# A change to a kernel

A Trainium2 kernel in Tile. Each change is traced through the code before it is run; then its result is given, and at the end why.

## The inputs

The reference program's inputs, by name, type and shape:

~~~text
x: float32 [32, 128, 512]
cond_1024: float32 [32, 512]
L0_cond_ln_g: float32 [512]
L0_cond_ln_b: float32 [512]
L0_cond_Wg: float32 [512, 512]
L0_cond_bg: float32 [512]
L0_cond_Wb: float32 [512, 512]
L0_cond_bb: float32 [512]
L0_cond_Wqkv: float32 [1536, 512]
L0_cond_bqkv: float32 [1536]
L0_cond_Wp: float32 [512, 512]
L0_cond_bp: float32 [512]
L0_cond_W1: float32 [2048, 512]
L0_cond_b1: float32 [2048]
L0_cond_W2: float32 [512, 2048]
L0_cond_b2: float32 [512]
L1_cond_norm1_w: float32 [512]
L1_cond_film1_w: float32 [512, 1024]
L1_cond_film1_b: float32 [1024]
L1_cond_q_w: float32 [512, 512]
L1_cond_q_b: float32 [512]
L1_cond_k_w: float32 [512, 512]
L1_cond_k_b: float32 [512]
L1_cond_v_w: float32 [512, 512]
L1_cond_v_b: float32 [512]
L1_cond_proj_w: float32 [512, 512]
L1_cond_proj_b: float32 [512]
L1_cond_norm2_w: float32 [512]
L1_cond_film2_w: float32 [512, 1024]
L1_cond_film2_b: float32 [1024]
L1_cond_mlp_w1: float32 [512, 2048]
L1_cond_mlp_b1: float32 [2048]
L1_cond_mlp_w2: float32 [2048, 512]
L1_cond_mlp_b2: float32 [512]
~~~

## The kernel

This version passes the check below.

~~~python
from contextlib import ExitStack
import concourse.bass as bass
import concourse.tile as tile
from concourse import mybir
from concourse.bass import ts
from concourse.masks import make_identity
from concourse._compat import with_exitstack
FP = mybir.dt.float32
FR = mybir.dt.float32r
AF = mybir.ActivationFunctionType
ALU = mybir.AluOpType
AX = mybir.AxisListType
B, N, D = 32, 128, 512
P = 128
KC = D // P
HEADS, HD = 16, 32
F = 4 * D
FC = F // P
G = 4
NG = B // G
EPS_LN = 1e-5
EPS_RMS = 1e-6
ISD = float(D) ** -0.5
C_BQ0, C_BK0, C_BV0, C_BK1, C_BV1, C_B1 = range(0, 24, 4)
NCOLS = C_B1 + FC
(R_BG, R_LNG, R_LNB, R_BB, R_SC1, R_SH1, R_N1, R_SC2, R_SH2, R_N2,
 R_BP0, R_BP1, R_B2, R_BQ1) = range(14)
PARTS = ((0, 0), (0, 1), (1, 0))
@with_exitstack
def cond_seq_kernel(ctx: ExitStack, tc, x, condT, wcond, w0, w1, wk1, wm1, wm2, cols, rows, out):
    nc = tc.nc
    ctx.enter_context(nc.allow_non_contiguous_dma(reason="broadcast rows"))
    const = ctx.enter_context(tc.tile_pool(name="const", bufs=1))
    big = ctx.enter_context(tc.tile_pool(name="big", bufs=19))
    dp = ctx.enter_context(tc.tile_pool(name="dp", bufs=6))
    pp = ctx.enter_context(tc.tile_pool(name="pp", bufs=8))
    lp = ctx.enter_context(tc.tile_pool(name="lp", bufs=7))
    sm = ctx.enter_context(tc.tile_pool(name="sm", bufs=4))
    dram = ctx.enter_context(tc.tile_pool(name="dram", bufs=1, space=bass.MemoryType.DRAM))
    ps_mm = ctx.enter_context(tc.tile_pool(name="ps_mm", bufs=2, space=bass.MemoryType.PSUM))
    ps_s = ctx.enter_context(tc.tile_pool(name="ps_s", bufs=2, space=bass.MemoryType.PSUM))
    ps_e = ctx.enter_context(tc.tile_pool(name="ps_e", bufs=4, space=bass.MemoryType.PSUM))
    def mm_tile(name):
        return ps_mm.tile([P, D], FP, tag="mm", name=name)
    def s_tile(name):
        return ps_s.tile([P, D], FP, tag="s", name=name)
    def e_bank(name):
        return ps_e.tile([P, D], FP, tag="e", name=name)
    def w_tile(name, dt=FR, shape=(P, KC, D)):
        return big.tile(list(shape), dt, tag="w", name=name)
    def d_tile(name, dt=FR, shape=(P, 2, D)):
        return dp.tile(list(shape), dt, tag="d", name=name)
    def p_tile(name, dt=FP, shape=(P, D)):
        return pp.tile(list(shape), dt, tag="p", name=name)
    def l_tile(name, dt=FP, shape=(P, D)):
        return lp.tile(list(shape), dt, tag="l", name=name)
    def r_tile(name):
        return const.tile([P, D], FP, tag="row", bufs=3, name=name)
    def chunks(t, n=KC):
        return t.rearrange("p (c f) -> p c f", c=n)
    def load(t, src, by=None):
        (by or nc.sync).dma_start(out=t, in_=src)
        return t
    def row_of(r, n=P, make=p_tile):
        t = make(f"row{r}")
        load(t[:n], rows[r].partition_broadcast(n))
        return t
    ident = const.tile([P, P], FP, name="ident")
    make_identity(nc, ident)
    nc.scalar.preload_act_table_set("natural_log_exp_and_others")
    neghalf = const.tile([P, 1], FP, name="neghalf")
    nc.gpsimd.memset(neghalf, -0.5)
    ones = const.tile([P, P], FP, name="ones")
    nc.gpsimd.memset(ones, 1.0)
    col = load(const.tile([P, NCOLS], FP, name="col"), cols)
    cT = load(const.tile([P, KC, B], FP, name="cT"), condT)
    pick = const.tile([P, G, P], FR, name="pick")
    rootd = const.tile([P, HD], FP, name="rootd")
    nc.vector.memset(rootd, float(D) ** 0.5)
    nmx = [const.tile([P, 4, 32], FP, name=f"nmx{j}") for j in range(2)]
    for t in nmx:
        nc.gpsimd.memset(t, 0.0)
    def split_sb(pair, sl, src, eng=None):
        hi, lo = (t[sl] for t in pair)
        nc.vector.tensor_copy(hi, src)
        (eng or nc.gpsimd).tensor_tensor(lo, src, hi.bitcast(FP), ALU.subtract)
    def split_ps(pair, sl, ps):
        hi, lo = (t[sl] for t in pair)
        nc.scalar.copy(hi, ps)
        nc.vector.tensor_tensor(lo, ps, hi.bitcast(FP), ALU.subtract)
    def w_pair(name):
        return w_tile(f"{name}h"), w_tile(f"{name}l")
    def d_pair(name):
        t = d_tile(name)
        return t[:, 0], t[:, 1]
    def load_split(name, src):
        pair = w_pair(name)
        for k in range(KC):
            st = load(p_tile(f"{name}s{k}"), src[:, k])
            split_sb(pair, (slice(None), k), st, nc.vector if k % 2 else nc.gpsimd)
        return pair
    def split_w(pair, raw, k, eng):
        hi, lo = (t[:, k] for t in pair)
        nc.scalar.copy(hi, raw[:, k])
        eng.tensor_tensor(lo, raw[:, k], hi.bitcast(FP), ALU.subtract)
    def sub(pair, *sl):
        return tuple(t[(slice(None), *sl)] for t in pair)
    def mm3(make, terms, done=None):
        calls = [(a[pa], b[pb]) for a, b in terms for pa, pb in PARTS]
        n = len(calls)
        st = {}
        def call(j):
            if j == 0:
                st["ps"] = make()
            nc.tensor.matmul(st["ps"], *calls[j], start=(j == 0), stop=(j == n - 1))
            if j == n - 1 and done:
                done(st["ps"])
        return [lambda j=j: call(j) for j in range(n)]
    def blocks(stream, n):
        def block(j):
            for call in stream[j : j + n]:
                call()
        return [lambda j=j: block(j) for j in range(0, len(stream), n)]
    def run(*streams):
        order = sorted(
            ((j + 0.5) / len(s), i, j) for i, s in enumerate(streams) for j in range(len(s))
        )
        for _, i, j in order:
            streams[i][j]()
    mod = [dram.tile([B, 2, D], FP, name=f"mod{j}") for j in range(2)]
    def cond_l0(wc, rows4, sel4):
        ps, psg = mm_tile("psc"), mm_tile("pscg")
        for q in (0, 96):
            nc.tensor.matmul(ps[q : q + B], sel4[:, q : q + 32], rows4, start=True, stop=False)
        nc.tensor.matmul(psg[:64], sel4[:, 32:96], rows4, start=True, stop=True)
        lng, lnb, a, b = (p_tile(f"c{nm}")[:B] for nm in ("lng", "lnb", "a", "b"))
        nc.scalar.copy(lng, psg[:B])
        nc.scalar.copy(lnb, psg[32 : 32 + B])
        yield
        for k in range(KC):
            for j, q in enumerate((0, 96)):
                nc.tensor.matmul(
                    ps[q : q + B], cT[:, k, :], wc[k // 2][:, 2 * j + k % 2],
                    start=False, stop=(k == KC - 1),
                )
        nc.scalar.copy(b, ps[96 : 96 + B])
        pairs = d_tile("cs")
        def parts(j, t):
            nc.sync.dma_start(out=mod[0][:, j], in_=t)
            nc.vector.tensor_copy(pairs[:B, j], t)
            nc.vector.tensor_tensor(
                pairs[32 : 32 + B, j], t, pairs[:B, j].bitcast(FP), ALU.subtract
            )
        nc.vector.tensor_tensor(a, ps[:B], lng, ALU.mult)
        parts(0, a)
        yield [pairs[: 2 * B, 0]]
        nc.vector.tensor_tensor(lnb, ps[:B], lnb, ALU.mult)
        nc.vector.tensor_tensor(b, b, lnb, ALU.add)
        parts(1, b)
        yield [pairs[: 2 * B, 1]]
    def cond_w(j):
        return load(w_tile(f"wc{j}", FP), wcond[:, j])
    def cond_layer(i, r_sc, r_sh, r_n):
        ws = [cond_w(2 + 2 * i + j) for j in range(2)]
        a = p_tile(f"ca{i}")
        for j, r in enumerate((r_sc, r_sh)):
            load(a[32 * j : 32 * j + 32], rows[r].partition_broadcast(32))
        n = row_of(r_n, B)[:B]
        def work():
            ps = mm_tile(f"psc{i}")
            for k in range(KC):
                for j in range(2):
                    nc.tensor.matmul(
                        ps[32 * j : 32 * j + 32], cT[:, k, :], ws[j][:, k],
                        start=(k == 0), stop=(k == KC - 1),
                    )
            nc.vector.tensor_tensor(a[: 2 * B], ps[: 2 * B], a[: 2 * B], ALU.add)
            nc.vector.scalar_tensor_tensor(a[:B], a[:B], 1.0, n, ALU.add, ALU.mult)
            if i == 1:
                turning.append(a)
                return
            for j in range(2):
                nc.sync.dma_start(out=mod[1 + i][:, j], in_=a[32 * j : 32 * j + 32])
        return work
    mod2d = dram.tile([P, KC, 2 * B], FP, name="mod2d")
    turning = []
    def cond_turn():
        (a,) = turning
        ps, t = s_tile("pscT"), p_tile("caT")
        for c in range(KC):
            nc.tensor.transpose(
                ps[:, ts(c, 2 * B)], a[: 2 * B, ts(c, P)], ident[: 2 * B, : 2 * B]
            )
        n = 2 * B * KC
        nc.scalar.copy(t[:, :n], ps[:, :n])
        nc.sync.dma_start(out=mod2d.rearrange("p c b -> p (c b)"), in_=t[:, :n])
    def mod_rows(layer, b):
        t = d_tile(f"mod{layer}_{b}", FP)
        load(
            t.rearrange("p a d -> p (a d)"),
            mod[layer][b].rearrange("a d -> (a d)").partition_broadcast(P),
        )
        return t[:, 0], t[:, 1]
    xs = [[x[ts(b, P), :] for b in range(B)]]
    for n in range(2):
        xs.append([dram.tile([P, D], FP, name=f"xs{n}_{b}") for b in range(B)])
    def load_x(layer, b, tag="x"):
        return load(l_tile(f"{tag}{layer}_{b}"), xs[layer][b])
    def stats_of(name, t, kind):
        st = sm.tile([P, 6], FP, tag="st", name=f"st{name}")
        nc.vector.bn_stats(st, t)
        mv = sm.tile([P, 2], FP, tag="mv", name=f"mv{name}")
        nc.vector.bn_aggr(mv, st)
        v = sm.tile([P, 1], FP, tag="v", name=f"v{name}")
        if kind == "ln":
            nc.vector.tensor_scalar(v, mv[:, 1:2], EPS_LN, None, ALU.add)
        else:
            nc.vector.scalar_tensor_tensor(
                v, mv[:, 0:1], mv[:, 0:1], mv[:, 1:2], ALU.mult, ALU.add
            )
            nc.vector.tensor_scalar(v, v, EPS_RMS, None, ALU.add)
        r = sm.tile([P, 1], FP, tag="r", name=f"r{name}")
        nc.gpsimd.tensor_tensor(r, v, neghalf, ALU.pow)
        return mv[:, 0:1], r
    hs = {}
    def spread(name, parts, b, sel):
        ps = mm_tile(name)
        nc.tensor.matmul(ps, sel[:, b], parts, start=True, stop=True)
        return ps
    class Prep:
        def __init__(self, layer, b, X=None, modulation=None):
            self.layer, self.b, self.name = layer, b, f"n{layer}_{b}"
            self.X = load_x(layer, b) if X is None else X
            self.sc, self.sh = modulation or mod_rows(layer, b)
            if layer == 1 and b % G == 0:
                us1[b // G] = sm.tile([P, G], FP, tag="us", name=f"us{self.name}")
        def stats(self):
            self.m, self.r = stats_of(self.name, self.X, "rms" if self.layer else "ln")
        def first(self):
            self.stats()
            self.scaled()
        def scaled(self):
            m = self.m
            self.h = p_tile(f"h{self.name}")
            if self.layer == 0:
                nc.vector.scalar_tensor_tensor(
                    self.h, self.X, m, self.sc, ALU.subtract, ALU.mult
                )
        def second(self):
            h, r = self.h, self.r
            if self.layer == 0:
                nc.vector.scalar_tensor_tensor(h, h, r, self.sh, ALU.mult, ALU.add)
                return
            nc.vector.scalar_tensor_tensor(h, self.X, r, self.sc, ALU.mult, ALU.mult)
            nc.gpsimd.tensor_tensor(h, h, self.sh, ALU.add)
        def third(self):
            if self.layer != 1:
                return
            g, i = divmod(self.b, G)
            nc.vector.scalar_tensor_tensor(
                self.X, self.h, 1.0, wu, ALU.mult, ALU.mult, accum_out=us1[g][:, i : i + 1]
            )
        def rest(self):
            g, i = divmod(self.b, G)
            if i == 0:
                hs[self.layer, g] = (
                    w_pair(self.name),
                    w_tile(f"{self.name}f", FP) if self.layer == 1 else None,
                )
            pair, full = hs[self.layer, g]
            ps = s_tile(f"pst{self.name}")
            for c in range(KC):
                nc.tensor.transpose(ps[:, ts(c, P)], self.h[:, ts(c, P)], ident)
            sl = (slice(None), slice(None), ts(i, P))
            if self.layer == 1:
                hi, lo = (t[sl] for t in pair)
                nc.scalar.copy(full[sl], chunks(ps))
                nc.scalar.copy(hi, chunks(ps))
                nc.gpsimd.tensor_tensor(lo, full[sl], hi.bitcast(FP), ALU.subtract)
            else:
                split_ps(pair, sl, chunks(ps))
    us1 = {}
    def prep(*a):
        p = Prep(*a)
        p.first()
        p.second()
        p.third()
        return p.rest
    row0 = r_tile("row0")
    wu = r_tile("wu")
    row1 = r_tile("row1")
    W0 = {}
    qk, vs, es, os_, mT = {}, {}, {}, {}, {}
    def weighted(name, w, o):
        acc = p_tile(name)
        nc.vector.tensor_scalar(acc, w[0], col[:, o : o + 1], None, ALU.mult)
        for k in range(1, KC):
            nc.vector.scalar_tensor_tensor(
                acc, w[k], col[:, o + k : o + k + 1], acc, ALU.mult, ALU.add
            )
        return acc
    def over_rows(name, acc):
        ps = mm_tile(name)
        nc.tensor.matmul(ps, ones, acc, start=True, stop=True)
        return ps
    def l0_row(got):
        acc, bp = got
        nc.vector.scalar_tensor_tensor(
            row0, over_rows("psrow0", acc), ISD, bp, ALU.mult, ALU.add
        )
    def values0(b):
        g, i = divmod(b, G)
        hT = hs[0, g][0]
        def done(ps):
            if i == 0:
                vs[g] = w_tile(f"v{g}", FP)
            nc.scalar.copy(vs[g][:, i], ps)
        return mm3(
            lambda: mm_tile(f"psv{b}"),
            [(sub(hT, k, ts(i, P)), sub(W0["v"], k)) for k in range(KC)],
            done,
        )
    def qk0(s):
        g, c = divmod(s, KC)
        hT = hs[0, g][0]
        qk[s] = d_tile(f"qk{s}", FP)
        streams = []
        for a, (nm, bias) in enumerate((("q", C_BQ0), ("k", C_BK0))):
            def done(ps, a=a, bias=bias):
                nc.scalar.activation(
                    qk[s][:, a], ps, AF.Identity, bias=col[:, bias + c : bias + c + 1], scale=1.0
                )
            streams.append(mm3(
                lambda nm=nm: mm_tile(f"ps{nm}{s}"),
                [(sub(W0[nm], k, ts(c, P)), sub(hT, k)) for k in range(KC)],
                done,
            ))
        return streams
    def energies(s):
        banks = [e_bank(f"pse{s}_{r}") for r in range(4)]
        q, k = qk[s][:, 0], qk[s][:, 1]
        def call(i, r):
            nc.tensor.matmul(
                banks[r][:, ts(i, P)],
                q[32 * r : 32 * r + 32, ts(i, P)],
                k[32 * r : 32 * r + 32, ts(i, P)],
                start=True, stop=True,
            )
        run([lambda i=i, r=r: call(i, r) for i in range(G) for r in range(4)])
        t = nmx[s % 2]
        nm = sm.tile([P, 4, G], FP, tag="nm", name=f"nm{s}")
        for r in range(4):
            nc.vector.tensor_reduce(nm[:, r], chunks(banks[r]), AX.X, ALU.max, negate=True)
        nc.vector.tensor_copy(t[:, :, :G].bitcast(FR), nm)
        nc.vector.tensor_tensor(t[:, :, G : 2 * G], nm, t[:, :, :G], ALU.subtract)
    def maxima(s):
        ps = e_bank(f"psm{s}")[:, :P]
        nc.tensor.transpose(ps, nmx[s % 2].rearrange("p r j -> p (r j)"), ident)
        mT[s] = sm.tile([P, P], FR, tag="mT", name=f"mT{s}", bufs=2)
        nc.scalar.copy(mT[s], ps)
    def exponentials(s):
        banks = [e_bank(f"pst{s}_{r}") for r in range(4)]
        q, k = qk[s][:, 0], qk[s][:, 1]
        for i in range(G):
            for r in range(4):
                rr = slice(32 * r, 32 * r + 32)
                nc.tensor.matmul(
                    banks[r][:, ts(i, P)], pick[rr, i], mT[s][rr], start=True, stop=False
                )
            for r in range(4):
                rr = slice(32 * r, 32 * r + 32)
                nc.tensor.matmul(
                    banks[r][:, ts(i, P)], k[rr, ts(i, P)], q[rr, ts(i, P)],
                    start=False, stop=True,
                )
        es[s] = []
        for r in range(4):
            e = p_tile(f"e{s}_{r}")
            nc.scalar.activation(e, banks[r], AF.Exp)
            es[s].append(e)
    def heads_out(s):
        g, c = divmod(s, KC)
        e, v = es.pop(s), vs[g]
        if c == 0:
            os_[g] = w_pair(f"o{g}")
        pso, pss = s_tile(f"pso{s}"), s_tile(f"pss{s}")
        for i in range(G):
            for r in range(4):
                rr = slice(32 * r, 32 * r + 32)
                nc.tensor.matmul(
                    pso[rr, ts(i, P)], v[:, i, 32 * (4 * c + r) : 32 * (4 * c + r) + 32],
                    e[r][:, ts(i, P)], start=True, stop=True,
                )
        for r in range(4):
            nc.tensor.matmul(
                pss[32 * r : 32 * r + 32], rootd, e[r], start=True, stop=True
            )
        w = p_tile(f"rs{s}")
        nc.scalar.activation(w, pss, AF.Ln)
        nc.scalar.activation(w, w, AF.Exp, scale=-1.0)
        nc.vector.tensor_tensor(pss, pss, w, ALU.mult)
        nc.vector.tensor_tensor(w, pso, w, ALU.mult)
        nc.vector.scalar_tensor_tensor(w, pss, 2.0, w, ALU.subtract, ALU.mult, reverse0=True)
        hi, lo = (t[:, c] for t in os_[g])
        nc.scalar.copy(hi, w)
        nc.gpsimd.tensor_tensor(lo, w, hi.bitcast(FP), ALU.subtract)
    class End:
        def __init__(self, b, late=False):
            self.b = b
            self.X = load_x(0, b, "xe")
            if not late:
                self.sc, self.sh = mod_rows(0, b)
        def bias(self):
            nc.gpsimd.tensor_tensor(self.X, self.X, row0, ALU.add)
        def stream(self):
            g, i = divmod(self.b, G)
            def done(ps):
                self.ps = ps
            return mm3(
                lambda: mm_tile(f"psp{self.b}"),
                [(sub(os_[g], k, ts(i, P)), sub(W0["p"], k)) for k in range(KC)],
                done,
            )
        def add(self):
            nc.vector.tensor_tensor(self.X, self.ps, self.X, ALU.add)
        def put_off(self):
            self.held = dram.tile([P, D], FP, name=f"held{self.b}")
            nc.sync.dma_start(out=self.held, in_=self.X)
        def take_up(self):
            self.X = load(l_tile(f"xl{self.b}"), self.held)
            self.sc, self.sh = mod_rows(0, self.b)
        def first(self):
            X = self.X
            m, self.r = stats_of(f"e{self.b}", X, "ln")
            self.t = p_tile(f"te{self.b}")
            nc.vector.scalar_tensor_tensor(self.t, X, m, self.sc, ALU.subtract, ALU.mult)
            nc.gpsimd.tensor_tensor(X, X, self.sh, ALU.add)
        def second(self):
            X = self.X
            nc.vector.scalar_tensor_tensor(X, self.t, self.r, X, ALU.mult, ALU.add)
            nc.sync.dma_start(out=xs[1][self.b], in_=X)
    cq = const.tile([P, KC], FP, name="cq")
    W1 = {}
    def l1_wu(acc):
        nc.scalar.copy(wu, over_rows("pswu", acc))
    w1d = [dram.tile([P, KC, D], FP, name=f"w1dm{q}") for q in "hl"]
    def l1_m(a, bb):
        banks = [e_bank(f"psm{c}") for c in range(KC)]
        def call(k, c):
            nc.tensor.matmul(
                banks[c], a[k][:, ts(c, P)], bb[k], start=(k == 0), stop=(k == KC - 1)
            )
        def done(c):
            pair = d_pair(f"w1m{c}")
            split_ps(pair, (slice(None),), banks[c])
            for t, q in zip(pair, w1d):
                nc.sync.dma_start(out=q[:, c], in_=t.bitcast(FP))
        return [lambda k=k, c=c: call(k, c) for k in range(KC) for c in range(KC)], done
    def l1_load():
        W1["m"] = w_pair("w1m")
        for t, q in zip(W1["m"], w1d):
            load(t.bitcast(FP), q)
    def l1_vp(a, bb, c):
        if c == 0:
            W1["vp"] = w_pair("w1vp")
        ps = mm_tile(f"psvp{c}")
        for k in range(KC):
            nc.tensor.matmul(ps, a[:, k], bb[k], start=(k == 0), stop=(k == KC - 1))
        split_ps(W1["vp"], (slice(None), c), ps)
    def l1_cq(c):
        w, bq = load(p_tile(f"wk{c}"), wk1[:, c]), row_of(R_BQ1)
        def work():
            nc.vector.scalar_tensor_tensor(
                w, w, 1.0, bq, ALU.mult, ALU.mult, accum_out=cq[:, c : c + 1]
            )
        return work
    def l1_row(got):
        acc, bp = got
        nc.vector.tensor_tensor(row1, over_rows("psrow1", acc), bp, ALU.add)
    Ts, V1, S1 = {}, {}, {}
    def keys1(g):
        hT = hs[1, g][0]
        Ts[g] = w_tile(f"T{g}", FP)
        calls = []
        for c in range(KC):
            def done(ps, c=c):
                nc.scalar.activation(
                    Ts[g][:, c], ps, AF.Identity, bias=cq[:, c : c + 1], scale=1.0
                )
            calls.append(mm3(
                lambda c=c: (e_bank if g or c else mm_tile)(f"psT{g}_{c}"),
                [(sub(W1["m"], k, ts(c, P)), sub(hT, k)) for k in range(KC)],
                done,
            ))
        return calls
    def values1(g):
        hT = hs[1, g][0]
        calls = []
        for i in range(G):
            def done(ps, i=i):
                if i % 2 == 0:
                    V1[g, "t"] = w_tile(f"V{g}_{i}", FR, (P, 2, 2, D))
                t = V1[g, "t"]
                V1[g, i] = t[:, i % 2, 0], t[:, i % 2, 1]
                split_ps(V1[g, i], (slice(None),), ps)
            calls.append(mm3(
                lambda i=i: mm_tile(f"psV{g}_{i}"),
                [(sub(hT, k, ts(i, P)), sub(W1["vp"], k)) for k in range(KC)],
                done,
            ))
        return calls
    def scores1(g):
        full = hs[1, g][1]
        ps = e_bank(f"pss{g}")
        S1[g] = ps
        def call(i, c):
            nc.tensor.matmul(
                ps[:, ts(i, P)], Ts[g][:, c, ts(i, P)], full[:, c, ts(i, P)],
                start=(c == 0), stop=(c == KC - 1),
            )
        return [lambda i=i, c=c: call(i, c) for i in range(G) for c in range(KC)]
    def softmax1(g):
        ps, us = S1[g], us1[g]
        nm = sm.tile([P, G], FP, tag="nm", name=f"nm1_{g}")
        nc.vector.tensor_reduce(nm, chunks(ps), AX.X, ALU.max)
        nc.vector.tensor_tensor(nm, nm, us, ALU.add)
        nc.vector.tensor_tensor(nm, us, nm, ALU.subtract)
        nc.vector.tensor_scalar(nm, nm, ISD, None, ALU.mult)
        total = sm.tile([P, G], FP, tag="total", name=f"total1_{g}")
        e = p_tile(f"e1_{g}")
        for i in range(G):
            nc.scalar.activation(
                e[:, ts(i, P)], ps[:, ts(i, P)], AF.Exp,
                bias=nm[:, i : i + 1], scale=ISD, accum_out=total[:, i : i + 1],
            )
        S1[g] = e, total
    def divided1(g):
        e, total = S1[g]
        inv = sm.tile([P, G], FP, tag="inv", name=f"inv1_{g}")
        nc.vector.reciprocal(inv, total)
        nc.vector.tensor_tensor(
            chunks(e), chunks(e), inv[:, :, None].to_broadcast([P, G, P]), ALU.mult
        )
        S1[g] = e
    def turn1(g):
        e = S1[g]
        pst = s_tile(f"psaT{g}")
        for i in range(G):
            nc.tensor.transpose(pst[:, ts(i, P)], e[:, ts(i, P)], ident)
        aT = d_pair(f"aT{g}")
        split_ps(aT, (slice(None),), pst)
        S1[g] = aT
    class Out:
        def __init__(self, b):
            self.b = b
            self.X = load_x(1, b, "xe")
        def bias(self):
            nc.gpsimd.tensor_tensor(self.X, self.X, row1, ALU.add)
        def stream(self):
            X = self.X
            g, i = divmod(self.b, G)
            def done(ps):
                nc.vector.tensor_tensor(X, ps, X, ALU.add)
                nc.sync.dma_start(out=xs[2][self.b], in_=X)
            return mm3(
                lambda: e_bank(f"pso1_{self.b}"), [(sub(S1[g], ts(i, P)), V1[g, i])], done
            )
    NA, FH, NP = 7, FC // 2, NG // 2
    C_A11, C_A12, C_S2, C_S3, C_A22, C_S1, C_S4 = range(NA)
    ad = dram.tile([FH, 2, P, NA * 2 * P], FP, name="ad")
    hTd = [dram.tile([P, KC, P], FP, name=f"hTd{b}") for b in range(B)]
    wb, At, Bt, ud = {}, {}, {}, {}
    class Weights:
        SLOTS = ((C_A11, 0), (C_A12, 1), (C_A22, 3), (C_S1, 3), (C_S3, 2), (C_S2, 0), (C_S4, 1))
        SUMS = {
            1: ((3, 2, 3, ALU.add),),
            2: ((2, 0, 2, ALU.subtract), (0, 3, 0, ALU.subtract)),
            3: ((1, 1, 0, ALU.subtract),),
        }
        TURNS = ((0, 1), (2,), (3,), (4, 5), (6,))
        def __init__(self, n):
            self.n = n
            self.q, self.k = divmod(n, 2)
            self.t = w_tile(f"wm{n}", FP)
            for j in range(2):
                load(self.t[:, 2 * j : 2 * j + 2], wm1[:, self.q + 2 * j, self.k :: 2])
        def heads(self, j):
            self.his = []
            for u in self.TURNS[j]:
                c, slot = self.SLOTS[u]
                hi = l_tile(f"wmh{self.n}{c}", FR)
                nc.scalar.copy(hi, self.t[:, slot])
                self.put(c, 0, hi)
                self.his.append((c, slot, hi))
        def tails(self, j):
            for c, slot, hi in self.his:
                lo = l_tile(f"wml{self.n}{c}", FR)
                nc.gpsimd.tensor_tensor(lo, self.t[:, slot], hi.bitcast(FP), ALU.subtract)
                self.put(c, 1, lo)
            for o, a, b, op in self.SUMS.get(j, ()):
                nc.gpsimd.tensor_tensor(self.t[:, o], self.t[:, a], self.t[:, b], op)
        def put(self, c, part, t):
            dst = ad[4 * self.q : 4 * self.q + 4, part, :, (2 * c + self.k) * P : (2 * c + self.k + 1) * P]
            nc.sync.dma_start(
                out=dst.rearrange("f p j -> p f j"), in_=chunks(t.bitcast(FP))
            )
    def a_load(n, h):
        t = w_tile(f"A{n}{'hl'[h]}").rearrange("p c f -> p (c f)")[:, : NA * 2 * P]
        load(t.bitcast(FP), ad[n % FH, h])
        At.setdefault(n, []).append(t.rearrange("p (c k f) -> p c k f", c=NA, k=2))
    class Tokens:
        def __init__(self, b):
            self.b, self.X = b, load_x(2, b)
        def first(self):
            _, r = stats_of(f"n2_{self.b}", self.X, "rms")
            self.h = p_tile(f"h2_{self.b}")
            nc.vector.tensor_scalar(self.h, self.X, r, None, ALU.mult)
        def rest(self):
            b = self.b
            ps, t = s_tile(f"pst2_{b}"), l_tile(f"hT2_{b}")
            for c in range(KC):
                nc.tensor.transpose(ps[:, ts(c, P)], self.h[:, ts(c, P)], ident)
            for c in range(KC):
                o = 2 * B * c + b
                nc.scalar.activation(
                    t[:, ts(c, P)], ps[:, ts(c, P)], AF.Identity,
                    bias=mod2[:, o + B : o + B + 1], scale=mod2[:, o : o + 1],
                )
            nc.sync.dma_start(out=hTd[b], in_=chunks(t))
    class Columns:
        def __init__(self, n, i):
            self.n, self.i = n, i
            self.r = [
                load(p_tile(f"hT{n}_{i}{j}", FP, (P, KC, P)), hTd[2 * G * n + G * j + i])
                for j in range(2)
            ]
        def work(self):
            n, i = self.n, self.i
            if i == 0:
                Bt[n] = [w_pair(f"B{n}{nm}") for nm in "xuv"]
                t = w_tile(f"B{n}y")
                Bt[n].append((t[:, :2], t[:, 2:]))
            r1, r2 = self.r
            t = d_tile(f"T{n}_{i}", FP, (P, 2 * KC, P))
            nc.vector.tensor_tensor(t[:, 0:2], r2[:, :2], r1[:, :2], ALU.subtract)
            nc.vector.tensor_tensor(t[:, 2:4], r2[:, 2:], r2[:, :2], ALU.subtract)
            nc.vector.tensor_tensor(t[:, 4:6], r2[:, 2:], t[:, 0:2], ALU.subtract)
            nc.vector.tensor_tensor(t[:, 6:8], t[:, 4:6], r1[:, 2:], ALU.subtract)
            for pair, src, eng in zip(
                Bt[n],
                (r1, t[:, :4], t[:, 4:], r2[:, 2:]),
                (nc.gpsimd, nc.gpsimd, nc.vector, nc.vector),
            ):
                hi, lo = (p[:, :, ts(i, P)] for p in pair)
                nc.scalar.copy(hi, src)
                eng.tensor_tensor(lo, src, hi.bitcast(FP), ALU.subtract)
    def hidden(n, fp):
        x, u, v, y = Bt[n]
        A = At.pop(n * FH + fp)
        cols_of = {C_A11: (x, 0), C_A12: (x, 2), C_S2: (v, 0), C_S3: (u, 2), C_A22: (v, 2), C_S1: (u, 0), C_S4: (y, 0)}
        t, late = {}, []
        def gelu(nm, half, f):
            nc.scalar.activation(
                t[nm], t[nm], AF.Gelu, bias=col[:, C_B1 + f : C_B1 + f + 1], scale=1.0
            )
            if half:
                ud[n, f] = dram.tile([P, D], FP, name=f"ud{n}_{f}")
                nc.sync.dma_start(out=ud[n, f], in_=t[nm])
                return
            us[f] = whole_u(n, 0, f, t[nm], late)
        def done(c, ps):
            if c == C_A11:
                t["a"] = p_tile(f"ca{n}_{fp}")
                nc.scalar.copy(t["a"], ps)
            elif c == C_A12:
                t["11"] = p_tile(f"c11{n}_{fp}")
                nc.vector.tensor_tensor(t["11"], ps, t["a"], ALU.add)
                gelu("11", 0, fp)
            elif c == C_S2:
                nc.vector.tensor_tensor(t["a"], ps, t["a"], ALU.add)
            elif c == C_S3:
                t["b"] = p_tile(f"cb{n}_{fp}")
                nc.vector.tensor_tensor(t["b"], ps, t["a"], ALU.add)
                late.pop()()
            elif c == C_A22:
                t["21"] = p_tile(f"c21{n}_{fp}")
                nc.vector.tensor_tensor(t["21"], t["b"], ps, ALU.subtract)
                gelu("21", 0, fp + FH)
            elif c == C_S1:
                nc.vector.tensor_tensor(t["a"], ps, t["a"], ALU.add)
                nc.vector.tensor_tensor(t["b"], ps, t["b"], ALU.add)
                gelu("b", 1, fp + FH)
            else:
                nc.vector.tensor_tensor(t["a"], ps, t["a"], ALU.add)
                late.pop()()
                gelu("a", 1, fp)
        us = {}
        products = [
            mm3(
                lambda c=c: (s_tile if c % 2 else mm_tile)(f"psh{n}_{fp}{c}"),
                [
                    (tuple(a[:, c, k] for a in A), sub(cols_of[c][0], cols_of[c][1] + k))
                    for k in range(2)
                ],
                lambda ps, c=c: done(c, ps),
            )
            for c in range(NA)
        ]
        return products, us
    def whole_u(n, half, f, t, late):
        pair = d_pair(f"u{n}{half}_{f}s")
        nc.scalar.copy(pair[0], t)
        late.append(
            lambda: nc.vector.tensor_tensor(pair[1], t, pair[0].bitcast(FP), ALU.subtract)
        )
        return pair
    def weighted_u(accs, f, u, first, last):
        def call(i, j):
            pa, pb = PARTS[j]
            nc.tensor.matmul(
                accs[i], u[pa][:, ts(i, P)], wb[f // 4][pb][:, f % 4, :],
                start=(first and j == 0), stop=(last and j == len(PARTS) - 1),
            )
        return [lambda i=i, j=j: call(i, j) for i in range(G) for j in range(len(PARTS))]
    class Sums:
        def __init__(self, h):
            self.h = h
            self.X = [load_x(2, h * G + i, "xe") for i in range(G)]
        def bias(self):
            for X in self.X:
                nc.gpsimd.tensor_tensor(X, X, row2, ALU.add)
        def end(self, accs):
            for i, X in enumerate(self.X):
                nc.vector.tensor_tensor(X, accs[i], X, ALU.add)
                nc.sync.dma_start(out=out[ts(self.h * G + i, P), :], in_=X)
    def banks(h):
        return [e_bank(f"acc{h}_{i}") for i in range(G)]
    def wb_piece(f):
        q, k = divmod(f, 4)
        if k == 0:
            wb[q] = w_pair(f"w2b{q}")
        st = load(p_tile(f"w2b{f}s"), wm2[:, q, k])
        split_sb(wb[q], (slice(None), k), st)
    def layer2(n, started=None):
        state = {"prep": None}
        last = n + 1 == NP
        us, accs, late = {}, None, []
        def hook(fp, j):
            b = 2 * G * (n + 1) + fp
            if not last:
                if j == 0:
                    state["prep"] = Tokens(b)
                if j == 2:
                    state["prep"].first()
                if j == 5:
                    state["prep"].rest()
            if n == 0 and fp + 1 < FH and j in (1, 4):
                wb_piece(fp + 1 + (FH if j == 4 else 0))
            if fp == FH - 1 and j == 2:
                state["sums"] = Sums(2 * n)
            if fp == FH - 1 and j == 6:
                state["sums"].bias()
        for fp in range(FH):
            if fp == 0 and started:
                us.update(started)
                for j in range(NA):
                    hook(fp, j)
            else:
                products, u = hidden(n, fp)
                w2 = []
                if fp:
                    accs = accs or banks(2 * n)
                    for f in (fp - 1, fp - 1 + FH):
                        w2 += weighted_u(accs, f, us.pop(f), f == 0, False)
                for j in range(NA):
                    run(products[j])
                    run(w2[j * len(w2) // NA : (j + 1) * len(w2) // NA])
                    hook(fp, j)
                us.update(u)
            for h in range(2):
                if n * FH + fp + 2 < NP * FH:
                    a_load(n * FH + fp + 2, h)
        def take(f):
            if f < FC:
                raw_u[f] = load(p_tile(f"ur{n}_{f}"), ud[n, f])
        def split(f):
            if f < FC:
                us2[f] = whole_u(n, 1, f, raw_u.pop(f), late)
                late.pop()()
        raw_u, us2 = {}, {}
        for f in range(3):
            take(f)
        split(0)
        for f in (FH - 1, FC - 1):
            run(weighted_u(accs, f, us.pop(f), False, f == FC - 1))
        state["sums"].end(accs)
        accs = banks(2 * n + 1)
        columns = {}
        for f in range(FC):
            take(f + 3)
            split(f + 1)
            i, q = divmod(f - 1, 3)
            if not last and 0 <= i < G and q == 0:
                columns[i] = Columns(n + 1, i)
            if not last and 0 <= i < G and q == 2:
                columns[i].work()
            if f == 11:
                state["sums"] = Sums(2 * n + 1)
            if f == 14:
                state["sums"].bias()
            run(weighted_u(accs, f, us2.pop(f), f == 0, f == FC - 1))
        state["sums"].end(accs)
    STEPS = KC * NG
    ENGINES = mybir.EngineType
    ordered = {ENGINES.PE, ENGINES.DVE, ENGINES.Activation, ENGINES.Pool}
    def by_chunk(tiles, j):
        return [tiles[k // 2][:, 2 * j + k % 2] for k in range(KC)]
    def load_two(name, src):
        tiles = [w_tile(f"{name}{h}", FP) for h in range(2)]
        for k in range(KC):
            dst = tiles[k // 2].rearrange("p (j k) d -> p j k d", j=2)[:, :, k % 2]
            load(dst, src[:, :2, k])
        return tiles
    raw, L1 = {}, {}
    with tc.manual_schedule(engines=ordered):
        rows4 = p_tile("rows4")[:4]
        load(rows4, rows[R_BG : R_BB + 1])
        w1r = load_two("w1r", w1)
        l1a, l1b = (by_chunk(w1r, j) for j in range(2))
        wc = load_two("wc", wcond)
        X0 = [load_x(0, i) for i in range(G)]
        sel4 = p_tile("sel4")[:4, :P]
        nc.vector.tensor_copy(
            sel4.rearrange("p (r j) -> p r j", r=4), ident[:4, :4, None].to_broadcast([4, 4, 32])
        )
        sel = p_tile("sel", FR, (P, G, P))[: 2 * B]
        for j in range(2):
            nc.vector.tensor_copy(
                sel[32 * j : 32 * j + B],
                ident[32 * j : 32 * j + B, 32 * j : 32 * j + G, None].to_broadcast([B, G, P]),
            )
        cond = cond_l0(wc, rows4, sel4)
        next(cond)
        product, product_end = l1_m(l1a, l1b)
        run(product[:8])
        for r in range(4):
            rows_r = slice(32 * r, 32 * r + 32)
            nc.vector.tensor_tensor(
                pick[rows_r],
                ident[rows_r, 32 * r : 32 * r + G, None].to_broadcast([32, G, P]),
                ident[rows_r, 32 * r + G : 32 * r + 2 * G, None].to_broadcast([32, G, P]),
                ALU.add,
            )
        preps = [Prep(0, i, X0[i], (None, None)) for i in range(G)]
        parts = next(cond)
        for nm, j in (("q", 0), ("k", 1), ("v", 2)):
            raw[nm] = load(w_tile(f"w0r{nm}", FP), w0[:, j], nc.scalar)
        preps[0].stats()
        parts += next(cond)
        preps[1].stats()
        W0.update({nm: w_pair(f"w0{nm}") for nm in "qk"})
        for i, p in enumerate(preps):
            p.sc, p.sh = (spread(f"spread{i}{j}", parts[j], i, sel) for j in range(2))
            p.scaled()
            p.second()
            if i + 2 < G:
                preps[i + 2].stats()
            run(product[8 + 2 * i : 10 + 2 * i])
            if i:
                preps[i - 1].rest()
            if i == 1:
                for k in range(KC):
                    split_w(W0["q"], raw["q"], k, nc.gpsimd)
        preps[-1].rest()
        for k in range(KC):
            split_w(W0["k"], raw["k"], k, nc.vector)
        first = [Prep(0, G), Prep(0, G + 1)]
        raw["p"] = load(w_tile("w0rp", FP), w0[:, 3])
        W0["v"] = w_pair("w0v")
        for k in range(KC):
            if k % 2 == 0:
                product_end(k)
                product_end(k + 1)
            split_w(W0["v"], raw["v"], k, nc.vector if k == 3 else nc.gpsimd)
        for stream in qk0(0):
            run(stream)
        for p in first:
            p.first()
            p.second()
        run(values0(0))
        run(values0(1))
        first[0].rest()
        for i in range(2, G):
            run(values0(i))
        W0["p"] = w_pair("w0p")
    ready = first[1]
    def l1_chunk(j, c):
        return load(d_tile(f"w1c{j}_{c}", FP, (P, KC, P)), w1[:, j, :, ts(c, P)])
    def row_stage():
        t = load(w_tile("w1r3", FP), w1[:, 3])
        L1[3] = [t[:, k] for k in range(KC)]
    def stage(work, get):
        def begin():
            got = get()
            return lambda: work(got)
        return begin
    extras = {
        0: stage(l1_wu, lambda: weighted("wwu", l1a, C_BK1)),
        1: stage(
            l0_row,
            lambda: (weighted("wrow0", [raw["p"][:, k] for k in range(KC)], C_BV0), row_of(R_BP0)),
        ),
        2: lambda: cond_layer(0, R_SC1, R_SH1, R_N1),
        3: lambda: cond_layer(1, R_SC2, R_SH2, R_N2),
        26: row_stage,
        27: stage(l1_row, lambda: (weighted("wrow1", L1[3], C_BV1), row_of(R_BP1))),
    }
    for c in range(KC):
        extras[8 + 2 * c] = lambda c=c: L1.update(cq=l1_cq(c))
        extras[9 + 2 * c] = lambda: L1["cq"]()
        extras[STEPS - KC + c] = stage(
            lambda a, c=c: l1_vp(a, L1[3], c), lambda c=c: l1_chunk(2, c)
        )
    FIRST1 = STEPS - G - 1
    def coming(s):
        if s + G + 2 < B:
            return Prep(0, s + G + 2)
        return Prep(1, s - FIRST1) if s >= FIRST1 else None
    W_FIRST, W_STEPS = 4, len(Weights.TURNS)
    with tc.manual_schedule(engines=ordered):
        new, end = coming(0), None
        staged = None
        for s in range(STEPS):
            q, k = qk0(s + 1) if s + 1 < STEPS else ([], [])
            energies(s)
            if ready:
                ready.third()
                ready.rest()
            if new:
                new.first()
            if end:
                end.bias()
            run(q)
            if s == STEPS - 1:
                staged()
                staged = None
            maxima(s)
            if end:
                run(end.stream())
                end.add()
                end.first()
            elif staged:
                staged()
                staged = None
            if new:
                new.second()
            wn, wj = divmod(s - W_FIRST, W_STEPS)
            if 0 <= wn < KC:
                weights.heads(wj)
                weights.tails(wj)
            exponentials(s)
            if end:
                end.second()
            if s == 0:
                staged = extras[0]()
            if s < KC:
                split_w(W0["p"], raw["p"], s, nc.gpsimd)
            coming_stage = extras[s + 1]() if s + 1 in extras else None
            run(k)
            if s == STEPS - 1:
                K = keys1(0)
                run(K[0])
            heads_out(s)
            ready, new = new, coming(s + 1) if s + 1 < STEPS else None
            end = End(s + 1 - G, s + 1 == STEPS) if s + 1 >= G else None
            if s + G < B:
                run(values0(s + G))
            if staged:
                staged()
            staged = coming_stage
            if s == 3:
                cond_turn()
            wn, wj = divmod(s + 1 - W_FIRST, W_STEPS)
            if 0 <= wn < KC and wj == 0:
                weights = Weights(wn)
            if s == STEPS - 2:
                l1_load()
        ends = [end]
        ready.third()
        ready.rest()
        new = Prep(1, G + 1)
        for u in range(3 * G - 1):
            if u % 3 == 0:
                new.first()
                ready, new = new, Prep(1, G + 2 + u // 3)
            elif u % 3 == 1 and u < 9:
                ready.second()
            i, q = divmod(u, 2)
            if i < G and q:
                ends[i].bias()
                run(ends[i].stream())
                ends[i].add()
                ends[i].put_off()
                if i + 1 < G:
                    ends.append(End((NG - 1) * G + i + 1, True))
            else:
                if u == 2 * (G - 1):
                    V = values1(0)
                run(K[i + 1] if i + 1 < G else V[max(i - G + 1, u - 2 * G + 1)])
            if u % 3 == 2 and u < 9:
                ready.third()
                ready.rest()
        mod2 = r_tile("mod2")
        load(mod2[:, : 2 * B * KC], mod2d.rearrange("p c b -> p (c b)"))
        at = [(2, 5), (3, 5), (4, 1), (4, 5), (5, 1), (5, 5), (6, 0), (6, 1)]
        batches = [0, 4, 1, 5, 2, 6, 3, 7]
        tokens, columns = {}, {}
        for g in range(NG - 1):
            K, V = keys1(g + 1), values1(g + 1)
            outs = []
            run(scores1(g))
            softmax1(g)
            for u in range(2 * G):
                slot = 2 * G * g + u
                for (ga, ua), b in zip(at, batches):
                    when = slot - 2 * G * ga - ua
                    if when == -2:
                        tokens[b] = Tokens(b)
                    if when == 0:
                        tokens[b].first()
                if 0 < u <= G:
                    outs.append(Out(g * G + u - 1))
                late = ends[g] if g < G else None
                if late and u == 0:
                    late.take_up()
                if late and u == 2:
                    late.first()
                if late and u == 4:
                    late.second()
                if u % 2 == 0:
                    if ready:
                        ready.second()
                elif new:
                    new.first()
                run(K[u] if u < G else V[u - G])
                if u % 2:
                    if ready:
                        ready.third()
                        ready.rest()
                    ready, new = new, Prep(1, new.b + 1) if new and new.b + 1 < B else None
                for (ga, ua), b in zip(at, batches):
                    if slot - 2 * G * ga - ua == 1:
                        tokens[b].rest()
                if u == 0:
                    divided1(g)
                if u == 1:
                    turn1(g)
                if 2 <= u <= G + 1:
                    outs[u - 2].bias()
                if 3 <= u <= 6:
                    run(outs[u - 3].stream())
                if g == NG - 2:
                    if u in (2, 3, 4, 6):
                        columns[u] = Columns(0, min(u - 2, G - 1))
                    if u - 1 in columns:
                        columns[u - 1].work()
                    if u >= 6:
                        a_load(0, u - 6)
        g = NG - 1
        outs = [Out(g * G + i) for i in range(G)]
        for f in (0, FH):
            wb_piece(f)
        for h in range(2):
            a_load(1, h)
        run(scores1(g))
        softmax1(g)
        products, started = hidden(0, 0)
        for j in range(3):
            run(products[j])
        divided1(g)
        run(products[3])
        turn1(g)
        for o in outs:
            o.bias()
        run(products[4])
        for i, o in enumerate(outs):
            run(o.stream())
            if i < 2:
                run(products[5 + i])
        row2 = load(r_tile("row2"), rows[R_B2].partition_broadcast(P))
        for n in range(NP):
            layer2(n, started if n == 0 else None)
def kernel(**inputs):
    import numpy as np
    import concourse.bacc as bacc
    from concourse.bass_utils import run_bass_kernel_spmd
    a = {k: np.asarray(v) for k, v in inputs.items()}
    def by_parts(*ws):
        w = np.concatenate(ws, axis=1)
        k, m = w.shape
        return w.reshape(k // P, P, m // D, D).transpose(1, 2, 0, 3)
    def chunked(v):
        return v.reshape(-1, P).T
    wqkv = a["L0_cond_Wqkv"].reshape(D, 3, D)
    bqkv = a["L0_cond_bqkv"].reshape(D, 3)
    f1b, f2b = a["L1_cond_film1_b"], a["L1_cond_film2_b"]
    cols = np.concatenate(
        [
            chunked(v)
            for v in (
                bqkv[:, 0], bqkv[:, 1], bqkv[:, 2],
                a["L1_cond_k_b"], a["L1_cond_v_b"], a["L1_cond_mlp_b1"],
            )
        ],
        axis=1,
    )
    rows = np.stack(
        [
            a["L0_cond_bg"], a["L0_cond_ln_g"], a["L0_cond_ln_b"], a["L0_cond_bb"],
            f1b[:D], f1b[D:], a["L1_cond_norm1_w"], f2b[:D], f2b[D:], a["L1_cond_norm2_w"],
            a["L0_cond_bp"], a["L1_cond_proj_b"], a["L1_cond_mlp_b2"], a["L1_cond_q_b"],
        ]
    )
    feeds = {
        "x": a["x"].reshape(B * N, D),
        "condT": a["cond_1024"].reshape(B, KC, P).transpose(2, 1, 0),
        "wcond": by_parts(
            a["L0_cond_Wg"].T, a["L0_cond_Wb"].T, a["L1_cond_film1_w"], a["L1_cond_film2_w"]
        ),
        "w0": by_parts(wqkv[:, 0].T, wqkv[:, 1].T, wqkv[:, 2].T, a["L0_cond_Wp"].T),
        "w1": by_parts(
            a["L1_cond_q_w"].T, a["L1_cond_k_w"].T, a["L1_cond_v_w"].T, a["L1_cond_proj_w"]
        ),
        "wk1": a["L1_cond_k_w"].reshape(KC, P, D).transpose(1, 0, 2),
        "wm1": by_parts(a["L1_cond_mlp_w1"]),
        "wm2": a["L1_cond_mlp_w2"].reshape(4, KC, P, D).transpose(2, 0, 1, 3),
        "cols": cols,
        "rows": rows,
    }
    nc = bacc.Bacc("TRN2", target_bir_lowering=False, num_devices=1, dynamic_dma_scratch_size=4096)
    arrays, args = {}, []
    for name, v in feeds.items():
        v = np.ascontiguousarray(v)
        arrays[f"in_{name}"] = v
        args.append(
            nc.dram_tensor(
                f"in_{name}", v.shape, mybir.dt.from_np(v.dtype), kind="ExternalInput"
            ).ap()
        )
    args.append(nc.dram_tensor("out_dram", (B * N, D), FP, kind="ExternalOutput").ap())
    with tile.TileContext(nc, schedule_with_timeline_sim=True) as tc:
        cond_seq_kernel(tc, *args)
    r = run_bass_kernel_spmd(nc, [arrays], core_ids=[0])
    return r.results[0]["out_dram"].reshape(B, N, D)
~~~

## The check

Each version is built for the chip and then run in the instruction-level simulator with its race detector on. The run must end, and the outputs must be finite and agree with the reference within bounds. A version can fail by a data race, a semaphore race, a deadlock, NaN or inf, wrong values, a read of memory that it has not written, or a refusal by the build. The simulator fills memory that was never written with NaN and refuses most reads of bytes that still belong to an earlier tile. Tile gives a tile its slot at its first write; tiles of one tag take their slots in the order in which the code first writes them, while other ready work may be reordered; a deadlock over slots is found when the kernel is built. The race detector takes semaphore waits and drains, with what follows from them, as order. Queue order serves between TensorE's matmuls and transposes, except in the row-tile case below; on another engine it does not order a compute instruction's write after an earlier compute instruction's read, whatever the distance. It also counts as data races, when nothing orders them, two engines on one PSUM bank and 32-partition quadrant, reads included; two matmuls from different row tiles of one tiling mode into one bank and quadrant; and two Pool instructions in which different Q7 cores both read or both write the same 16 partitions, the cores being counted from each operand's start partition. A wait on an engine's compute instruction covers its earlier compute instructions. Most reads of SBUF or PSUM bytes last written under another tensor's name are refused, padding included.

## Change 1, to the kernel above

~~~diff
--- before.py
+++ after.py
@@ -7,6 +7,7 @@
 from concourse._compat import with_exitstack
 FP = mybir.dt.float32
 FR = mybir.dt.float32r
+U16 = mybir.dt.uint16
 AF = mybir.ActivationFunctionType
 ALU = mybir.AluOpType
 AX = mybir.AxisListType
@@ -612,18 +613,24 @@
         def __init__(self, b):
             self.b, self.X = b, load_x(2, b)
         def first(self):
-            _, r = stats_of(f"n2_{self.b}", self.X, "rms")
-            self.h = p_tile(f"h2_{self.b}")
-            nc.vector.tensor_scalar(self.h, self.X, r, None, ALU.mult)
+            b, X = self.b, self.X
+            _, r = stats_of(f"n2_{b}", X, "rms")
+            nc.vector.tensor_scalar(X, X, r, None, ALU.mult)
+            halves = p_tile(f"h2_{b}", U16, (P, 2, D))
+            nc.scalar.copy(halves, X.bitcast(U16).rearrange("p (d e) -> p e d", e=2))
+            self.t = l_tile(f"hT2_{b}", U16, (P, 2 * KC, P))
+            nc.sync.dma_start_transpose(out=self.t, in_=halves.rearrange("p e d -> p (e d)"))
         def rest(self):
             b = self.b
-            ps, t = s_tile(f"pst2_{b}"), l_tile(f"hT2_{b}")
-            for c in range(KC):
-                nc.tensor.transpose(ps[:, ts(c, P)], self.h[:, ts(c, P)], ident)
+            t = l_tile(f"hm2_{b}")
+            nc.vector.tensor_copy(
+                t.bitcast(U16).rearrange("p (f e) -> p e f", e=2),
+                self.t.rearrange("p (e c) f -> p e (c f)", e=2),
+            )
             for c in range(KC):
                 o = 2 * B * c + b
                 nc.scalar.activation(
-                    t[:, ts(c, P)], ps[:, ts(c, P)], AF.Identity,
+                    t[:, ts(c, P)], t[:, ts(c, P)], AF.Identity,
                     bias=mod2[:, o + B : o + B + 1], scale=mod2[:, o : o + 1],
                 )
             nc.sync.dma_start(out=hTd[b], in_=chunks(t))
@@ -1012,8 +1019,8 @@
                 ready.rest()
         mod2 = r_tile("mod2")
         load(mod2[:, : 2 * B * KC], mod2d.rearrange("p c b -> p (c b)"))
-        at = [(2, 5), (3, 5), (4, 1), (4, 5), (5, 1), (5, 5), (6, 0), (6, 1)]
-        batches = [0, 4, 1, 5, 2, 6, 3, 7]
+        at = [(1, 5), (2, 5), (3, 5), (4, 1), (4, 5), (5, 1), (5, 5), (6, 0)]
+        batches = [0, 1, 4, 5, 2, 6, 3, 7]
         tokens, columns = {}, {}
         for g in range(NG - 1):
             K, V = keys1(g + 1), values1(g + 1)
@@ -1049,7 +1056,7 @@
                         ready.rest()
                     ready, new = new, Prep(1, new.b + 1) if new and new.b + 1 < B else None
                 for (ga, ua), b in zip(at, batches):
-                    if slot - 2 * G * ga - ua == 1:
+                    if slot - 2 * G * ga - ua == 2:
                         tokens[b].rest()
                 if u == 0:
                     divided1(g)
@@ -1060,20 +1067,21 @@
                 if 3 <= u <= 6:
                     run(outs[u - 3].stream())
                 if g == NG - 2:
-                    if u in (2, 3, 4, 6):
-                        columns[u] = Columns(0, min(u - 2, G - 1))
+                    if u in (1, 2, 3, 5):
+                        columns[u] = Columns(0, min(u - 1, G - 1))
                     if u - 1 in columns:
                         columns[u - 1].work()
-                    if u >= 6:
-                        a_load(0, u - 6)
+                    if u == 6:
+                        for h in range(2):
+                            a_load(0, h)
         g = NG - 1
         outs = [Out(g * G + i) for i in range(G)]
+        run(scores1(g))
+        softmax1(g)
         for f in (0, FH):
             wb_piece(f)
         for h in range(2):
             a_load(1, h)
-        run(scores1(g))
-        softmax1(g)
         products, started = hidden(0, 0)
         for j in range(3):
             run(products[j])
~~~

### Trace

1. The hunks, in order.
 - `U16` is a new dtype name.
 - `Tokens.first` scales X in place, writes `halves` (tag "p", [128,2,512] U16), and takes a new tag "l" tile `self.t` ([128,8,128] U16) as the target of a transposing DMA on SP.
 - `Tokens.rest` drops the PE transposes and `s_tile`, and takes another tag "l" tile, `hm2`. DVE fills it, four in-place ScalarE activations scale it, and a DMA stores it to `hTd`.
 - `at` and `batches` are new lists.
 - `rest()` runs at offset 2 instead of 1.
 - In group 6, `Columns` moves one u earlier and both `a_load(0, h)` run at u == 6.
 - `scores1`/`softmax1` now precede `wb_piece` and `a_load(1, h)`.

2. Data mapping. X bitcast to U16 has 1024 elements; "p (d e) -> p e d" gives [128,2,512], so `halves[tok, e, d]` is half e of X[tok, d]. ScalarE computes in fp32, and integers below 65536 are exact in it, so the copy keeps the bits. It goes SBUF to SBUF, so the PSUM narrow-write rule does not apply. The size is 2*512*2 = 2048 B, equal to the old p tile. The DMA puts column 128k+p of the 1024 columns at t[p, k, tok]. With k = 4e+c, `self.t.rearrange("p (e c) f -> p e (c f)")` yields half e of X[tok, 128c+p]. The DVE copy writes it to U16 position 2*(128c+tok)+e of `hm2`, which is the old PSUM content. DVE conversion of u16 is likewise exact.

3. Is the transposing DMA legal? Per the Trainium skill's DMA page, it must be issued from SP or ACT, use 2-byte data, have a partition count divisible by 16, and write SBUF. SP, uint16, 128 partitions and an SBUF target meet these. All such DMAs share `nc.sync`, so there is no second transposing stream, and no remote write exists. Tile creates the waits from copy to DMA to DVE copy.

4. Are all bytes written first? The copy fills all 1024 halves, the transpose covers 8*128*128 elements, and the DVE copy fills both halves of all 512 words. The activations then read and write identical addresses in place on one engine, with one column block each. `mod2` is loaded before the loop. This closes.

5. Are `xs[2][b]` rows ready for the earlier tokens? `Out` for batch 4g+i stores at u = i+3 of group g. Batch 0 loads at slot 8*1+5-2 = 11, while it was stored in group 0 at slot 3. Batch 4 loads at slot 27 and was stored in group 1. Batch 7 loads at slot 46. Each comes after its store.

6. Slots of tag "l": `lp` has `bufs=7`. Users inside the g loop are Prep X (`ready` and `new`), the late `End` X for g < 4, `Out` X, and Tokens X plus now `self.t` and `hm2`. The order within one u is: token load, token first, `Out` load, `take_up`, `new.first`, K/V, `ready.third` and the new `Prep` load, token rest, `bias`, `Out` stream. Can the longer life of `self.t` overfill seven?

7. First trip with a token, g=1. At u=3: ready, new, late, Out0, Out1 is 5; token X makes 6, Out2 makes 7. The Prep exchange keeps 7, and the Out0 stream leaves 6. At u=4: Out3 makes 7, `late.second` and Out1 leave 5. At u=5: X ends, then t makes 5. At u=7 the rest needs few slots. This closes at exactly 7; groups 2 and 3 repeat it.

8. Middle trip, g=4. Entry (4,1) has batch 5: load at slot 31, first at 33, rest at 33+2 = 35. Entry (4,5) has batch 2: load at 37-2 = 35. Both meet at g=4, u=3. At slot 33, `hT2_5` is taken and X of batch 5 ends; Out0 loads there and Out1 loads at 34.

9. Slot 35 in code order. Before it, the live tiles are ready, new, `hT2_5`, Out0, Out1, which is 5. `Tokens(2)` loads X: 6. `Out` i=2 loads: 7. `ready.third()` ends the X of batch 25, and `Prep(1, 27)` loads into its place: 7. Next `tokens[5].rest()` makes `hm2_5` and first writes it with `nc.vector.tensor_copy`: an eighth tile.

10. Which of the seven could be released before that copy?
 - X of batch 26 is still read by `ready.second()` at u=4, and X of batch 27 later.
 - `hT2_5` is the source of this very copy.
 - X of token 2 is read in `first()` at slot 37.
 - Out0 needs `nc.vector.tensor_tensor(X, ps, X, ALU.add)` in its stream, run after `rest()` in the same u; Out1 and Out2 come later still.

11. Could reordering rescue it? The block is `tc.manual_schedule(engines=ordered)` with DVE in `ordered`, so the add for Out0 stays behind the blocked copy. Same-tag first writes follow code order, so `hm2_5` cannot take its slot before the Prep 27 load. The copy needs a slot that only later DVE work frees. The cycle is closed.

12. Last trips. Group 5, u=3 (slot 43) repeats it: rest of (5,1) at 41+2, load of (5,5) at 45-2, with Preps 30 and 31 live. In group 6 the Preps are gone, and slot 50 has ample room. In `layer2` at fp=7, `hT2` plus four `Sums` tiles plus `hm2` is 6, which fits.

13. Did the old code fit at g=4? Its rest came at offset 1 (slot 34), with no `self.t` held from `first`, and its single l tile was freed before the slot-35 loads. The overlap is new.

14. The remaining reorderings (`Columns`, `a_load`, `wb_piece`) read tensors whose producers precede them: group 0's column tokens 0 and 4 are finished by slot 31, well before slot 49.

15. Weighing: the data mapping and the transposing DMA hold, while tag "l" needs eight slots against seven at g=4, u=3, on every schedule that keeps DVE order. The forecast is a slot deadlock found at build.

Verdict before the run: it deadlocks (chance of passing: 5 in 100).

### Result

The version deadlocked.

~~~text
DeadlockException: Deadlock detected!
Tile row2_9963 (needed by I-9964, InstDMACopy from kernel.py::63) is waiting for a slot of tag 'row' of pool 'const' (bufs=3); all of that tag's slots are held by mod2_7501, row1_174, wu_173.
Tile hm2_5_9006 (needed by I-9007, InstTensorCopy from kernel.py::626) is waiting for a slot of tag 'l' of pool 'lp' (bufs=7); all of that tag's slots are held by hT2_5_8894, x1_26_8934, x1_27_9002, x2_2_8965, xe1_16_8896, xe1_17_8946, xe1_18_8967.
If the tiles on a line above must be live at the same time, raise bufs= for their tag or give some of them another tag.
  line 1159, in kernel: with tile.TileContext(nc, schedule_with_timeline_sim=True) as tc:
~~~

## Trying a fix

Steps 9 to 11 found this: `hm2_5` is the eighth "l" tile behind the seven holders listed (bufs=7), and step 12 gives its repeat. The `row2` line follows, since `wu` awaits later DVE work. Tag "p" can hold `hm2`, curing both trips.

~~~diff
--- before.py
+++ after.py
@@ -623,5 +623,5 @@
         def rest(self):
             b = self.b
-            t = l_tile(f"hm2_{b}")
+            t = p_tile(f"hm2_{b}")
             nc.vector.tensor_copy(
                 t.bitcast(U16).rearrange("p (f e) -> p e f", e=2),
~~~

Without `hm2`, tag "l" peaks at seven at g=4 and g=5, u=3, and the copy frees `hT2`. Tag "p" has eight slots of the same size; at u=3 `h` and `e1` are finished, at slot 50 two column tiles are live, and in `layer2` about five or six tiles. No SBUF is added. The remaining risk is a hidden fault in the transposing DMA, its 16-bit layout, or the tightly filled tag "w". Chance of passing: 80 in 100.

The patched version passed the check.

The run confirms that both messages are gone and that the check passes; the patched version was not run on a chip. The patch cures the fault: `hm2` no longer waits for an "l" slot that only later VectorE work frees. No part of the change is given up; each `hm2` now takes a "p" slot until its store. By the slot count, calling `tokens[b].rest()` after the `Out` stream would also free a slot in time; that was not run. The "p" counts were not measured by the run.

## Why change 1 failed

A tile waits at its first write for a slot of its tag, and under `tc.manual_schedule(engines=ordered)`, when that write is on an engine in `ordered` (here DVE), nothing placed behind it on the same engine can free one. Both rules come from the check and the schedule that the code sets. Before the change no "l" tile was held from `first()` to `rest()`, and `rest()` ran one step earlier, at slot 34, so its only "l" tile came before the loads of slot 35.

On a chip. The build stops while the instructions are being ordered, so no program exists and nothing reaches a chip.

The trace in hindsight. The forecast was right, and steps 9 to 11 decided it. The recount of slots 31, 33, 35 and 37, and of the seven-tile peak in group 1, agrees with the trace. Step 12's repeat in group 5 was not reached in the failing version, because the build stopped first; the patched version moves `hm2` there too. The trace did not foresee the `row2` line, which does not alter the cause. The patched version keeps the u16 transposing DMA and the moved `Columns` and `a_load` calls, so its pass bears out steps 2 to 5 and 14 as far as the check reaches.

To carry over. When a change holds a pool tile longer or adds a tile of its tag, list the tag's live tiles at each step where uses overlap. Under an ordered schedule, check that some holder is released by work that does not itself wait for the new tile's first write, whether through data, through a slot or through the order of its engine.
